# A change to a kernel

A Trainium2 kernel in raw Bass. Each change is traced through the code before it is run; then its result is given, and at the end why.

## The inputs

The reference program's inputs, by name, type and shape:

~~~text
x: float32 [6250, 128]
src: int32 [100000]
dst: int32 [100000]
edge_attr_16: float32 [100000, 16]
L0_gnn_Wq: float32 [128, 128]
L0_gnn_Wk: float32 [128, 128]
L0_gnn_Wv: float32 [128, 128]
L0_gnn_W0: float32 [128, 128]
L0_gnn_ln1_g: float32 [128]
L0_gnn_ln1_b: float32 [128]
L0_gnn_fc1_w: float32 [128, 512]
L0_gnn_fc1_b: float32 [512]
L0_gnn_fc2_w: float32 [512, 128]
L0_gnn_fc2_b: float32 [128]
L0_gnn_ln2_g: float32 [128]
L0_gnn_ln2_b: float32 [128]
L1_gnn_req_emb: float32 [1, 16]
L1_gnn_W1f: float32 [160, 128]
L1_gnn_b1f: float32 [128]
L1_gnn_W2f: float32 [128, 128]
L1_gnn_b2f: float32 [128]
L1_gnn_W1b: float32 [160, 128]
L1_gnn_b1b: float32 [128]
L1_gnn_W2b: float32 [128, 128]
L1_gnn_b2b: float32 [128]
L1_gnn_Wu: float32 [128, 128]
L1_gnn_bu: float32 [128]
L1_gnn_eps: float32 [1]
~~~

## The kernel

This version passes the check below. Parts that the changes do not touch are left out, as marked.

~~~python
from contextlib import ExitStack
import concourse.bass as bass
from concourse import mybir
F32 = mybir.dt.float32
BF16 = mybir.dt.bfloat16
I32 = mybir.dt.int32
ALU = mybir.AluOpType
ACT = mybir.ActivationFunctionType
AX_X = mybir.AxisListType.X
ds = bass.ds
P = 128
N = 6250
D = 128
E = 100000
H = 8
DH = D // H
FF = 512
FC = FF // P
EA = 16
HALF = E // 2
EPS = 1e-5
BIG = 1e30
NT = 125
TILES = N // NT
GRP = 5
GROUPS = TILES // GRP
# ... lines 27 to 30 left out
W = P
G = 14
CH = G * P
NW = N + W
PIECES = ((0, 4), (4, 3), (7, 4), (11, 3))
NP_ = len(PIECES)
PVA = 7
HW = H * G
RING = 4
# ... lines 40 to 44 left out
ITERS0 = -(-(NB0 + N // W - RING) // RING)
assert RING * ITERS0 + RING + 4 <= TE <= P
BLK = -(-HALF // CH)
NB = 2 * BLK
assert NB == NB0
BASE1 = BLK * CH
END1 = BASE1 + HALF
ALL1 = (NB + 1) * CH
ITERS1 = -(-(NB + N // W - RING) // RING)
assert RING * ITERS1 + RING + 4 <= TE <= P
EG = 7
KE = EG * EA
KR = KE - EA
EN = EG * D
NE = G // EG
MAGIC = 1.5 * 2 ** 23
FAR = 1e5
BASE = 8
EP, EQ = 125, 400
def gnn_kernel(nc, x, src, dst, ea, wq, wk, wv, w0, ln1g, ln1b, fc1w, fc1b, fc2w, fc2b, ln2g, ln2b,
               req, w1f, b1f, w2f, b2f, w1b, b1b, w2b, b2b, wu, bu, eps, out):
    with ExitStack() as ctx:
# ... lines 67 to 72 left out
        kv_tab = dram("kv_tab", (N, 2 * D), F32)
        q_tab = dram("q_tab", (NW, D), F32)
        y_tab = dram("y_tab", (2 * N, D), F32)
        d0 = dram("d0", (ALL0 + DC,), F32)
        i0 = dram("i0", (ALL0,), I32)
        d1 = dram("d1", (ALL1,), F32)
        i1 = dram("i1", (ALL1,), I32)
        ea1 = dram("ea1", (ALL1, EA), F32)
        firsts = [dram(f"first{l}", (NB,), F32) for l in range(2)]
        tabs = [dram(f"tab{l}", (TE, 5), I32) for l in range(2)]
        negs = [dram(f"neg{l}", (TE,), F32) for l in range(2)]
        ways = dram("ways", (TE, 2), F32)
        xs = sb("xs", [P, TILES * D])
# ... lines 86 to 90 left out
        w0_sb = sb("w0_sb", [P, D])
        fc1_sb = sb("fc1_sb", [P, FF])
        fc2_sb = sb("fc2_sb", [P, FC, D])
        fc1b_sb = sb("fc1b_sb", [P, FC])
        rows = sb("rows", [P, 5, D])
        w1x = sb("w1x", [P, 2 * D])
        w1blk = sb("w1blk", [KE + 1, 2 * EN])
        w2u = sb("w2u", [P, 3 * D])
        b2col = sb("b2col", [P, 2])
        bucol = sb("bucol", [P, 1])
        dbu = sb("dbu", [2, D])
        epsc = sb("epsc", [P, 1])
        eps_ln = sb("eps_ln", [P, 1])
        tab_sb = [sb(f"tab_sb{l}", [1, 5 * TE], I32) for l in range(2)]
        iters_sb = sb("iters_sb", [1, 4], I32)
# ... lines 106 to 109 left out
        eat = sb("eat", [P, 2 * G * EA])
        eaT = sb("eaT", [KE + 1, 2 * NE * P])
        mark = sb("mark", [P, 4])
        ARENA = 32864
        arena = sb("arena", [P, ARENA])
        top = [0]
        def carve(n, start=None):
            if start is not None:
                top[0] = start
            a = arena[:, top[0]:top[0] + n]
            top[0] += n
            assert top[0] <= ARENA, top[0]
            return a
# ... lines 123 to 128 left out
        idx = carve(RING * G).bitcast(I32)
# ... lines 130 to 151 left out
        w1r = carve(2 * D)[0:EA]
        reql = carve(KE + 1)[0:EA]
        b1row = carve(2 * D)[0:1]
        reql_one = carve(KE + 1)[0:1]
        w2wu = carve(4 * D)
        assert top[0] <= hot0 + 2 * CH
        xT = carve(2 * GRP * P, 0)
# ... lines 159 to 165 stand in the diff
        assert FW >= ALL0 + DC - 1 - E and FW >= BASE1 - HALF
        fill = carve(FW)
        carve(0, small)
        iota_r = carve(64)
        first = carve(NB + 2)
# ... lines 171 to 176 left out
        nTa = carve(GRP * NT, 0)
# ... lines 178 to 186 left out
        yst = carve(2 * GRP * 2 * D)
# ... lines 188 to 193 left out
        idx1 = carve(2 * G).bitcast(I32)
# ... lines 195 to 205 left out
        s_w = sem("s_w"); s_w2 = sem("s_w2"); s_w3 = sem("s_w3"); s_blk = sem("s_blk"); s_dst = sem("s_dst")
        s_x = [sem(f"s_x{k}") for k in range(GROUPS // 2)]
# ... lines 208 to 210 left out
        s_ca = sem("s_ca"); s_cv = sem("s_cv"); s_kvo = [sem(f"s_kvo{k}") for k in range(3)]
        s_pre = sem("s_pre"); s_d0 = sem("s_d0"); s_arr = sem("s_arr"); s_ea = sem("s_ea"); s_eac = sem("s_eac")
        s_first = [sem(f"s_first{l}") for l in range(2)]
        s_tab = sem("s_tab"); s_tabo = [sem(f"s_tabo{l}") for l in range(2)]
        s_tabi = [sem(f"s_tabi{l}") for l in range(2)]
        s_dv = sem("s_dv"); s_wq = sem("s_wq"); s_init = sem("s_init"); s_bank = sem("s_bank"); s_wu = sem("s_wu")
# ... lines 217 to 221 left out
        l_g = [[sem(f"l_g{u}_{k}") for k in range(NP_)] for u in range(RING)]
        l_hot = sem("l_hot"); l_sq = sem("l_sq"); l_hT = sem("l_hT"); l_q = sem("l_q"); l_prod = sem("l_prod")
        l_dif = sem("l_dif"); l_penl = sem("l_penl"); l_dcr = sem("l_dcr"); l_paq = sem("l_paq"); l_paqc = sem("l_paqc")
# ... lines 225 to 235 left out
        n_y = sem("n_y"); n_ys = sem("n_ys"); n_yo = sem("n_yo"); n_yfree = sem("n_yfree")
# ... lines 237 to 241 left out
        m_dcr = sem("m_dcr"); m_sel = sem("m_sel"); m_hot = sem("m_hot"); m_eTp = sem("m_eTp"); m_eT = sem("m_eT"); m_u = sem("m_u")
        m_hid = sem("m_hid"); m_con = sem("m_con"); m_agg = sem("m_agg"); m_acc = sem("m_acc")
        f_o = sem("f_o"); f_r = sem("f_r"); f_x = sem("f_x"); f_tp = sem("f_tp"); f_var = sem("f_var"); f_sd = sem("f_sd")
        f_out = sem("f_out"); f_dma = sem("f_dma")
        block = ctx.enter_context(nc.Block())
# ... lines 247 to 252 stand in the diff
        def bases(eng, *pairs):
            for s_, lag in pairs:
                eng.sem_inc(s_, BASE - lag)
        def counter(eng, name, start):
            c = eng.alloc_register(name)
            eng.reg_mov(c, start)
            return c
        def passes3(eng, one_pass):
            one_pass(0, None, None)
            one_pass(1, 0, None)
            with eng.Fori(0, GROUPS - 2) as i:
                one_pass(i + 2, i + 1, i)
            one_pass(None, GROUPS - 1, GROUPS - 2)
            one_pass(None, None, GROUPS - 1)
# ... lines 267 to 285 left out
        def _(sp):
            for k, w in enumerate((wq, wk, wv)):
                sp.dma_start(wqkv[:, k * D:(k + 1) * D], w).then_inc(s_w, 16)
            x_rows = x.rearrange("(p t) d -> p t d", t=TILES)
            span = 2 * GRP
            for k in range(GROUPS // 2):
                sp.dma_start(v3(xs[:, :], TILES)[0:NT, k * span:(k + 1) * span, :], x_rows[:, k * span:(k + 1) * span, :]).then_inc(s_x[k], 16)
                if k == 0:
                    sp.dma_start(v3(xs[:, :], TILES)[NT:P, :, :], x_rows[0:P - NT, :, :]).then_inc(s_xr, 16)
            one = lambda a: a.rearrange("(a n) -> a n", a=1)
            sp.wait_ge(s_pool, 3)
            sp.dma_start(one(d0[0:1]), fill[0:1, 0:1]).then_inc(s_d0, 16)
            sp.dma_start(one(d0[E + 1:ALL0 + DC]), fill[1:2, 0:ALL0 + DC - 1 - E]).then_inc(s_d0, 16)
            sp.wait_ge(s_pre, 1)
            sp.dma_start(d0[1:1 + E].rearrange("(h p c) -> p h c", h=2, c=EQ), v3(dstf, 2)[0:EP]).then_inc(s_d0, 16)
            sp.wait_ge(s_d0, 48)
            marks = lambda a: a[0:NB * CH].rearrange("(b c) -> b c", c=CH)[:, 0:1]
            sp.dma_start(firsts[0].rearrange("(b c) -> b c", c=1), marks(d0[1:1 + NB * CH]), allow_slow_non_contiguous=True).then_inc(s_first[0], 16)
            gap, tail = BASE1 - HALF, ALL1 - END1
            sp.dma_start(one(d1[HALF:BASE1]), fill[0:1, 0:gap]).then_inc(s_ea, 16)
            sp.dma_start(one(d1[END1:ALL1]), fill[0:1, 0:tail]).then_inc(s_ea, 16)
            for h, b in ((0, 0), (1, BASE1)):
                sp.dma_start(d1[b:b + HALF].rearrange("(p c) -> p c", c=EQ), v3(dstf, 2)[0:EP, h, :]).then_inc(s_ea, 16)
            sp.wait_ge(s_first[0], 16)
            spread = lambda l: sp.dma_start(first[:, 0:NB], firsts[l].rearrange("(a b) -> a b", a=1).to_broadcast([P, NB])).then_inc(s_first[l], 16)
            spread(0)
            sp.dma_start(one(i0[E:ALL0]), fill[2:3, 0:ALL0 - E].bitcast(I32)).then_inc(s_arr, 16)
            sp.dma_start(i0[0:E].rearrange("(h p c) -> p h c", h=2, c=EQ), v3(srci, 2)[0:EP]).then_inc(s_arr, 16)
            sp.dma_start(q_tab[N:NW, :].rearrange("(p a) f -> p (a f)", p=16), fill[4:20, 0:W * D // 16]).then_inc(s_arr, 16)
            sp.dma_start(one(i1[HALF:BASE1]), fill[2:3, 0:gap].bitcast(I32)).then_inc(s_ea, 16)
            sp.dma_start(one(i1[END1:ALL1]), fill[2:3, 0:tail].bitcast(I32)).then_inc(s_ea, 16)
            sp.dma_start(ea1[HALF:BASE1, :].rearrange("(p a) f -> p (a f)", p=16),
                         fill[4:20, 0:gap * EA // 16]).then_inc(s_ea, 16)
            sp.dma_start(ea1[END1:ALL1, :].rearrange("(p a) f -> p (a f)", p=16),
# ... lines 320 to 326 stand in the diff
                sp.dma_start(negs[l].rearrange("(p c) -> p c", c=1), tbe[0:TE, 5:6]).then_inc(s_tabo[l], 16)
                if l:
                    sp.dma_start(ways, tbe[0:TE, 7:9]).then_inc(s_tabo[l], 16)
            def load_table(l):
                sp.wait_ge(s_tabo[l], 32 + 16 * l)
                sp.dma_start(tab_sb[l][:, :], tabs[l].rearrange("(a e) f -> a (e f)", a=1)).then_inc(s_tabi[l], 16)
# ... lines 333 to 374 stand in the diff
                off = entry0(chunk, 0, NB * CH)
                sp.dma_start(v3(idx, RING)[:, r, :], by_lane(i0[ds(off, CH)])).then_inc(l_ix[r], 16)
            def load_heads(chunk, r):
                off = entry0(chunk, 0, NB * CH)
                sp.dma_start(v3(dcol, RING)[:, r, 0:G], by_lane(d0[ds(off, CH)])).then_inc(l_ld[r], 16)
                sp.dma_start(v3(dcol, RING)[:, r, G:DC], by_lane(d0[ds(off + G, CH)])[:, 0:2]).then_inc(l_ld[r], 16)
            def load_line(chunk):
                off = entry0(chunk, 0, NB * CH)
                sp.dma_start(dstb, d0[ds(off, DB)].rearrange("(a n) -> a n", a=1).to_broadcast([P, DB])).then_inc(l_db, 16)
# ... lines 384 to 389 stand in the diff
                u = r % 2
                if b_ is not None:
                    sp.wait_ge(s_d0, 48)
                    sp.wait_ge(l_dcr, picked)
                load_heads(new + 2, (r + 2) % RING)
                sp.wait_ge(s_arr, 16 * 3)
                sp.wait_ge(l_ml, ended)
                load_index(new + 4, r)
                sp.wait_ge(s_d0, 48)
                sp.wait_ge(l_hT, formed)
                load_line(new + 3)
                sp.wait_ge(s_arr, 16 * 3)
                sp.wait_ge(l_q, asked)
                load_queries(new + 3, 1 - u)
                for c in (ended, picked, formed):
                    sp.reg_add(c, c, 1)
                sp.reg_add(asked, asked, NP_)
                if r == RING - 1:
                    sp.reg_add(all_i, all_i, 16)
# ... lines 409 to 429 stand in the diff
            passes4(sp, sp_edges, n0, 4)
            for r in range(RING):
                sp.wait_ge(s_init, 3)
                sp.wait_ge(l_ix[r], all_i)
                sp.wait_ge(l_ld[r], all_d if r < 2 else all_f)
            sp.wait_ge(s_init, 3)
            sp.wait_ge(l_db, all_l)
            sp.wait_ge(l_qw[0], all_d)
            sp.wait_ge(l_qw[1], all_e)
            sp.sem_inc(l_over, 1)
# ... lines 440 to 449 stand in the diff
            sp.wait_ge(m_buf, 4)
            n1 = sp.value_load(iters_sb[0:1, 1:2], min_val=1, max_val=ITERS1)
            spent = counter(sp, "spent", BASE + NP_)
            copied = counter(sp, "copied", BASE + 1)
# ... lines 454 to 456 left out
            sp.sem_inc(f_dma, 32)
            eat_s = v3(eat, 2)
            def offset(chunk):
                return sp.value_load(tab_sb[1][0:1, ds(5 * chunk, 1)], min_val=0, max_val=NB * CH)
            def load_attr(chunk, u):
                off = offset(chunk)
                sp.dma_start(eat_s[:, u, :], ea1[ds(off, CH), :].rearrange("(p g) f -> p (g f)", g=G)).then_inc(m_at[u], 16)
            def load_edges(chunk, u):
                off = offset(chunk)
                sp.dma_start(v3(idx1, 2)[:, u, :], i1[ds(off, CH)].rearrange("(p g) -> p g", g=G)).then_inc(m_ix[u], 16)
                sp.dma_start(v3(dcol1, 2)[:, u, :], d1[ds(off, CH)].rearrange("(p g) -> p g", g=G)).then_inc(m_ld[u], 16)
# ... lines 468 to 472 left out
            def sp_msgs(r, new, a_, b_, c_):
                u = r % 2
                if new is not None:
# ... lines 476 to 480 left out
                    sp.reg_add(spent, spent, NP_)
                    sp.reg_add(prepared, prepared, 1)
                if c_ is not None:
                    base = sp.value_load(tab_sb[1][0:1, ds(5 * c_ + 1, 1)], min_val=0, max_val=N - W)
                    sp.wait_ge(f_out, made)
                    sp.wait_ge(f_dma, stored)
                    sp.dma_start(out[ds(base, W), :], v3(fout, 2)[:, 1 - u, :]).then_inc(f_dma, 16)
                    sp.reg_add(made, made, 1)
                    sp.reg_add(stored, stored, 16)
            load_attr(0, 0)
            load_attr(1, 1)
            load_edges(0, 0)
# ... lines 493 to 499 stand in the diff
            g = nc.gpsimd
            g.memset(ident[:, :], 0.0).then_inc(s_const, 1)
            g.memset(ones[:, :], 1.0).then_inc(s_const, 1)
            pool.wait_ge(s_const, 2)
# ... lines 504 to 511 left out
            pool.wait_ge(s_pool, 2)
            g.memset(fill[0:1, :], -1.0).then_inc(s_pool, 1)
            g.iota(iota_r, [[RING, 64]], base=0, channel_multiplier=0, allow_small_or_imprecise_dtypes=True).then_inc(s_pool, 1)
            g.memset(eat[:, :], 0.0)
            g.memset(eaT[:, :], 1.0)
# ... lines 517 to 522 stand in the diff
                pool.wait_ge(s_kvo[k], 32 * len(range(k, GROUPS, KVR)))
            pool.wait_ge(s_d0, 48)
            pool.wait_ge(s_arr, 16 * 3)
            pool.wait_ge(s_ea, 16 * 10)
            pool.wait_ge(s_tabi[0], 32)
            pool.sem_inc(s_init, 1)
            pool.wait_ge(s_init, 3)
            slot_free = counter(pool, "slot_free", BASE - RING + 1)
            landed = counter(pool, "landed", 16)
            n0 = pool.value_load(iters_sb[0:1, 0:1], min_val=1, max_val=ITERS0)
            kv_s = kv.rearrange("p (u g d) -> p u g d", u=RING, g=G)
            def gather_chunk(r):
                pool.wait_ge(s_init, 3)
                pool.wait_ge(l_ix[r], landed)
                pool.wait_ge(l_pvb, slot_free)
                for k, (s0, n) in enumerate(PIECES):
# ... lines 539 to 544 left out
            with pool.Fori(0, n0):
# ... lines 546 to 551 left out
            def pool_pass(new, mid, old):
                if new is not None:
                    pool.wait_ge(n_h1, new + 1)
                    g.tensor_tensor(v3(h1c[:, ds((new % 2) * (GRP * D), GRP * D)], GRP), v3(h1, GRP),
                                    rows[:, 2:3, :].to_broadcast([P, GRP, D]), ALU.add).then_inc(n_h1c, 1)
                if old is not None:
                    pool.wait_ge(n_xT, old + 1)
# ... lines 559 to 565 stand in the diff
            pool.wait_ge(s_tabi[1], 48)
            n1 = pool.value_load(iters_sb[0:1, 1:2], min_val=1, max_val=ITERS1)
            yg_s = yg.rearrange("p (u g d) -> p u g d", u=RING, g=G)
            def gather_edges(r):
                u = r % 2
# ... lines 571 to 573 left out
                for k, (s0, n) in enumerate(PIECES):
                    for t in range(s0, s0 + n):
                        g.indirect_dma_start(yg_s[:, r, t, :], None, y_tab,
# ... lines 577 to 586 left out
                gather_ring()
            pool.wait_ge(m_buf, 4)
            pool.wait_ge(m_ix[0], landed)
            pool.wait_ge(m_ix[1], landed)
            g.memset(mark[:, 1:2], 0.0)
# ... lines 592 to 626 stand in the diff
                    act_first(i + 1)
                if i >= KVR:
                    act.wait_ge(s_kvo[i % KVR], 32 * (i // KVR))
                for t in range(GRP):
                    j = i * GRP + t
# ... lines 632 to 637 stand in the diff
            a.activation(w1blk[KR:KE + 1, :].rearrange("p (k g d) -> p k g d", k=2, g=EG),
                         bank(1)[KR:KE + 1, 0:2 * D].rearrange("p (k d) -> p k d", k=2)[:, :, None, :].to_broadcast([KE + 1 - KR, 2, EG, D]),
                         ACT.Copy).then_inc(s_wcp, 1)
            act.wait_ge(s_wcp, 2)
            for k, w in enumerate((w1f, w1b)):
                act.dma_start(w1blk[KR:KE, (k + 1) * EN - D:(k + 1) * EN], w[D:D + EA, :]).then_inc(s_w3, 16)
# ... lines 644 to 646 left out
            act.wait_ge(s_init, 3)
            act.wait_ge(s_njc, 1)
            n0 = act.value_load(iters_sb[0:1, 0:1], min_val=1, max_val=ITERS0)
            bases(act, (l_penl, 0), (l_paqc, 0), (l_e, 0), (l_cur, 0), (l_avT, 0), (l_sq, 0))
# ... lines 651 to 655 left out
            asked = counter(act, "act_asked", BASE)
            contrib_s = contrib.rearrange("p (u g h w) -> p u g h w", u=2, g=G, h=H)
            def lane_masks(chunk, u, r):
# ... lines 659 to 662 left out
                a.activation(line, line, ACT.Square, bias=njc[:, ds(chunk, 1)]).then_inc(l_sq, 1)
                act.wait_ge(l_sq, plus2)
                if asked_from(chunk):
                    act.wait_ge(l_q, asked)
                a.activation(ucol[:, ds(chunk, 1)], line[:, CH - 1:CH], ACT.Relu, scale=-1.0, bias=1.0)
                a.activation(hotT.rearrange("n (u g e) -> n u g e", u=2, g=G)[:, u, :, :], line.rearrange("n (e g) -> n g e", g=G),
                             ACT.Relu, scale=-1.0, bias=1.0).then_inc(l_hT, 1)
# ... lines 670 to 672 left out
            def penalties(u, r):
# ... lines 674 to 676 left out
                a.activation(v3(penl, RING)[:, r, 0:HW].rearrange("p (h g) -> p h g", h=H)[:, :, 1:G],
                             steps[:, None, 1:G].to_broadcast([P, H, G - 1]), ACT.Copy, scale=-BIG).then_inc(l_penl, 1)
                act.reg_add(plus1, plus1, 1)
            def act_edges(r, new, a_, b_, c_, e_):
                u = r % 2
                if b_ is not None:
                    a.activation(v3(dcr, 2)[:, u, :], v3(dcol, RING)[:, (r + 2) % RING, 1:G + 1], ACT.Identity,
                                 bias=nj[0][:, ds(b_, 1)]).then_inc(l_dcr, 1)
                if c_ is not None:
                    a.activation(uc[:, 1 - u:2 - u], ucol[:, ds(c_, 1)], ACT.Copy)
                    act.wait_ge(l_agg, minus3)
                    a.activation(v3(cur, 2)[:, 1 - u, :], bank(5)[:, 0:RW], ACT.Copy).then_inc(l_cur, 1)
                if e_ is not None:
                    base = act.value_load(tab_sb[0][0:1, ds(5 * e_ + 1, 1)], min_val=0, max_val=N)
                    act.wait_ge(l_ra, minus4)
                    a.activation(nodes[:, ds(base, W)], bank(7)[:, 0:W], ACT.Copy).then_inc(l_avT, 1)
# ... lines 693 to 701 left out
                act.reg_add(asked, asked, NP_)
# ... lines 703 to 705 left out
            act.reg_mov(asked, BASE + NP_)
            passes4(act, act_edges, n0, 4)
# ... lines 708 to 712 left out
            def relu(new, c):
                act.wait_ge(n_f1, new * FC + (c + 1))
                a.activation(v3(ffT, FC)[:, c, :], bank(4 + 2 * (c % 2), 2)[:, 0:GRP * P], ACT.Relu,
                             bias=fc1b_sb[:, c:c + 1]).then_inc(n_f1s, 1)
# ... lines 717 to 720 left out
            def act_pass(new, mid, old):
# ... lines 722 to 744 left out
                if old is not None:
                    act.wait_ge(n_xTp, old + 2)
                    act.wait_ge(n_x1c, old + 1)
                    a.activation(nTx, bank(0, 2)[:, 0:GRP * P], ACT.Copy).then_inc(n_xT, 1)
                    act.wait_ge(n_y, old + 1)
                    act.wait_ge(n_yfree, old + 1)
# ... lines 751 to 757 stand in the diff
            n1 = act.value_load(iters_sb[0:1, 1:2], min_val=1, max_val=ITERS1)
            bases(act, (m_eT, 0), (m_con, 0), (m_dcr, 0), (m_sel, 0), (f_r, 0), (f_sd, 0))
            prev = counter(act, "act_prev", BASE - 1)
            older = counter(act, "act_older", BASE - 2)
            third = counter(act, "act_third", BASE + 3)
# ... lines 763 to 767 left out
            def act_rows(chunk, u, before):
                act.wait_ge(m_ld[u], landed_)
                act.wait_ge(m_hot, before)
                a.activation(dcr1, v3(dcol1, 2)[:, u, :], ACT.Identity, bias=nj[1][:, ds(chunk, 1)]).then_inc(m_dcr, 1)
                a.activation(v3(sel, 2)[:, u, :], way_sb[:, ds(chunk * 2, 2)], ACT.Copy).then_inc(m_sel, 1)
            def act_attr(u, made_):
                act.wait_ge(m_eTp, made_)
                a.activation(v3(eaT, 2)[0:KE, u, :], bank(4)[0:KE, 0:NE * P], ACT.Copy).then_inc(m_eT, 1)
# ... lines 776 to 780 left out
            def act_msgs(r, new, a_, b_, c_):
# ... lines 782 to 792 left out
                if b_ is not None:
# ... lines 794 to 796 left out
                    a.activation(outT, bank(4)[:, NE * P:NE * P + W], ACT.Relu, bias=bucol[:, :]).then_inc(f_r, 1)
# ... lines 798 to 812 left out
        def _(pe):
# ... lines 814 to 818 left out
            def pe_first(i):
# ... lines 820 to 822 left out
                for t in range(GRP):
                    j = i * GRP + t
                    last = tp(bank(0, 2)[:, t * P:t * P + NT], xs[0:NT, j * D:(j + 1) * D], ident[0:NT, 0:NT])
                last.then_inc(s_xTp, 1)
            pe_first(0)
            for i in range(GROUPS):
                if i + 1 < GROUPS:
                    pe_first(i + 1)
                pe.wait_ge(s_xT, i + 1)
                for t in range(GRP):
                    j = i * GRP + t
                    if j >= 6:
                        pe.wait_ge(*((s_cv, vecs(j - 6)) if j % 2 else (s_ca, acts(j - 6))))
                    mm(bank(2 + j % 6)[0:NT, 0:QKV], v3(xT, 2)[:, i % 2, t * P:t * P + NT], wqkv[:, :]).then_inc(s_kv, 1)
            pe.wait_ge(s_ca, acts(TILES - 1))
            pe.wait_ge(s_cv, vecs(TILES - 1))
            pe.wait_ge(s_w2, 16 * (9 + 6 + 5 + 2 * (EG - 1) + 3))
            pe.wait_ge(s_blk, 5)
            for k in range(2):
                last = tp(bank(0)[:, k * D:(k + 1) * D], w2wu[:, k * D:(k + 1) * D], ident[:, :])
            last.then_inc(s_wmm, 1)
            for k in range(2):
                mm(bank(1)[0:KE + 1, k * D:(k + 1) * D], reql[:, :], w1r[:, k * D:(k + 1) * D], start=True, stop=False)
                last = mm(bank(1)[0:KE + 1, k * D:(k + 1) * D], reql_one[:, :], b1row[:, k * D:(k + 1) * D], start=False, stop=True)
            last.then_inc(s_wmm, 1)
            pe.wait_ge(s_wcp, 1)
            for k in range(2):
                mm(bank(2)[:, k * D:(k + 1) * D], w2u[:, k * D:(k + 1) * D], w2wu[:, 2 * D:3 * D])
            mm(bank(3)[0:2, 0:D], b2col[:, :], w2wu[:, 2 * D:3 * D]).then_inc(s_wmm, 1)
            pe.wait_ge(s_init, 3)
            pe.wait_ge(s_wcp, 4)
            n0 = pe.value_load(iters_sb[0:1, 0:1], min_val=1, max_val=ITERS0)
# ... lines 855 to 859 left out
            bases(pe, (l_q, 0), (l_lr, 0), (l_cd, 0), (l_agg, 0), (l_ra, 0))
# ... lines 861 to 867 left out
            def queries(u, k, again):
                s0, n = PIECES[k]
                if k == 0:
                    pe.wait_ge(s_init, 3)
                    pe.wait_ge(l_qw[u], window)
                    pe.wait_ge(l_hT, plus1)
# ... lines 874 to 879 left out
                if k == NP_ - 1:
# ... lines 881 to 883 left out
            def pe_edges(r, new, a_, b_, c_, e_):
# ... lines 885 to 895 left out
                if a_ is not None:
                    pe.wait_ge(s_init, 3)
# ... lines 898 to 936 left out
            def pe_pass(new, mid, old):
# ... lines 938 to 947 left out
                if new is not None:
                    pe.wait_ge(n_aT, new + 1)
                    for t in range(GRP):
                        last = mm(bank(0, 2)[0:NT, t * D:(t + 1) * D], nTa[:, t * NT:(t + 1) * NT], w0_sb[:, :])
                    last.then_inc(n_emb, 1)
                if mid is not None:
# ... lines 954 to 958 left out
                    for t in range(GRP):
                        for c in range(FC):
                            last = mm(bank(2, 2)[:, t * D:(t + 1) * D], v3(ffT, FC)[:, c, t * P:(t + 1) * P], fc2_sb[:, c, :],
                                      start=(c == 0), stop=(c == FC - 1))
                    last.then_inc(n_f2, 1)
                if old is not None:
# ... lines 965 to 969 left out
                    for t in range(GRP):
                        last = mm(bank(4, 3)[:, t * 2 * D:(t + 1) * 2 * D], nTx[:, t * P:(t + 1) * P], w1x[:, :])
                    last.then_inc(n_y, 1)
            pe.sem_inc(n_xTp, 1)
            passes3(pe, pe_pass)
            pe.wait_ge(n_ys, GROUPS + 1)
# ... lines 976 to 978 left out
            pe.wait_ge(s_tabi[1], 48)
            n1 = pe.value_load(iters_sb[0:1, 1:2], min_val=1, max_val=ITERS1)
            bases(pe, (m_eTp, 0), (m_u, 0), (m_agg, 0), (f_o, 0), (f_tp, 0))
# ... lines 982 to 992 left out
            def attr_T(u):
                pe.wait_ge(m_at[u], landed_)
                for k in range(NE):
                    last = tp(bank(4)[0:KE, k * P:(k + 1) * P], eat_s[:, u, k * KE:(k + 1) * KE], ident[:, :])
                last.then_inc(m_eTp, 1)
            def attr(u, j, way):
                s0, n = PIECES[j]
                k, a0 = divmod(s0, EG)
                mm(bank(j)[:, 0:n * D], eaT_s[:, u, k * P:(k + 1) * P], w1blk[:, ds(way + a0 * D, n * D)]).then_inc(m_u, 1)
            def pe_msgs(r, new, a_, b_, c_):
                u = r % 2
                w = 1 - u
                if new is not None:
                    way = pe.value_load(tab_sb[1][0:1, ds(5 * (new + 1) + 3, 1)], min_val=0, max_val=EN)
# ... lines 1007 to 1009 left out
                    for k, (s0, n) in enumerate(PIECES):
# ... lines 1011 to 1013 left out
                        if k == NP_ - 1:
# ... lines 1015 to 1019 left out
                if a_ is not None:
                    base = pe.value_load(tab_sb[1][0:1, ds(5 * a_ + 1, 1)], min_val=0, max_val=N - W)
# ... lines 1022 to 1025 left out
                    mm(to, w2u[:, 0:D], acc1[:, ds(base, W)], start=True, stop=False)
                    mm(to, w2u[:, D:2 * D], acc1[:, ds(base + NW, W)], start=False, stop=False)
                    mm(to, w2u[:, 2 * D:3 * D], nodes[:, ds(base, W)], start=False, stop=False)
                    mm(to, dbu[:, :], deg[0:2, ds(base, W)], start=False, stop=True).then_inc(f_o, 1)
# ... lines 1030 to 1042 left out
            way = pe.value_load(tab_sb[1][0:1, 3:4], min_val=0, max_val=EN)
            pe.wait_ge(m_eT, now)
            for j in range(NP_):
# ... lines 1046 to 1052 left out
        def _(dve):
            v = nc.vector
            tt, ts = v.tensor_tensor, v.tensor_scalar
            link = linker(dve, s_dv)
            v.memset(ps[:, :], 0.0).then_inc(s_bank, 1)
            dve.wait_ge(s_w, 48)
            ts(wqkv[:, 0:D], wqkv[:, 0:D], DH ** -0.5, None, ALU.mult).then_inc(s_wq, 1)
            v.memset(w1blk[:, :], 0.0).then_inc(s_blk, 1)
            v.memset(reql[:, :], 0.0).then_inc(s_blk, 1)
# ... lines 1062 to 1068 stand in the diff
            def chunk_table(l):
                nv, rows_ = NB, TE
                dve.wait_ge(s_first[l], 32)
                v.memset(first[:, 0:1], 0.0)
                link(v.memset(first[:, NB:NB + 1], float(N - 1)))
                link(tt(nch[:, 0:nv], first[:, 1:nv + 1], first[:, 0:nv], ALU.subtract))
                link(ts(nch[:, 0:nv], nch[:, 0:nv], 1.0 / W, -0.5 * (W - 1) / W, ALU.mult, ALU.add))
                v.tensor_copy(spos[:, 0:nv], first[:, 0:nv])
                link(ts(nch[:, 0:nv], nch[:, 0:nv], MAGIC, None, ALU.add))
                link(ts(nch[:, 0:nv], nch[:, 0:nv], -MAGIC, 1.0, ALU.add, ALU.add))
                link(v.tensor_tensor_scan(cum[:, 0:nv], ones[:, 0:nv], nch[:, 0:nv], 0.0, op0=ALU.mult, op1=ALU.add))
                step = float(W)
                link(tt(nch[:, 0:nv], cum[:, 0:nv], nch[:, 0:nv], ALU.subtract))
                link(ts(nch[:, 0:nv], nch[:, 0:nv], -step, None, ALU.mult))
                link(tt(spos[:, 0:nv], spos[:, 0:nv], nch[:, 0:nv], ALU.add))
                link(ts(col[0:1, 0:1], cum[0:1, nv - 1:nv], -float(RING), None, ALU.add))
                link(ts(hotv[0:1, 0:64], iota_r[0:1, :], col[0:1, 0:1], 0.0, ALU.is_lt, ALU.add, accum_out=col[0:1, 1:2]))
                link(v.tensor_copy(iters_sb[0:1, l:l + 1], col[0:1, 1:2]))
# ... lines 1087 to 1089 left out
                link(ts(hotv[0:rows_, 0:nv], cum[0:rows_, 0:nv], k, 0.0, ALU.is_le, ALU.add, accum_out=which))
                link(ts(hotv[0:rows_, 0:nv], iota_row[0:rows_, 0:nv], which, None, ALU.is_equal))
                link(tt(hotv[0:rows_, 0:nv], hotv[0:rows_, 0:nv], spos[0:rows_, 0:nv], ALU.mult))
                link(v.tensor_reduce(off, hotv[0:rows_, 0:nv], AX_X, ALU.add))
                link(ts(tile, k, step, None, ALU.mult))
                link(tt(off, off, tile, ALU.add))
                end = (N, N - 1)[l]
                link(ts(below, which, float(nv), float(2 * E), ALU.is_ge, ALU.mult))
                link(tt(off, off, below, ALU.add))
                link(ts(off, off, float(end), None, ALU.min))
                entry = tbe[0:rows_, 0:5].bitcast(I32)
                if l:
                    link(ts(way, which, float(BLK), None, ALU.is_ge))
                    ts(entry[:, 0:1], which, float(CH), None, ALU.mult)
                    ts(entry[:, 1:2], off, float(N - W), None, ALU.min)
                    v.scalar_tensor_tensor(entry[:, 2:3], way, float(NW), off, ALU.mult, ALU.add)
                    v.tensor_copy(entry[:, 4:5], off)
                    ts(entry[:, 3:4], way, float(EN), None, ALU.mult)
                    ts(tbe[0:rows_, 5:6], off, -1.0, None, ALU.mult)
                    ts(tbe[0:rows_, 7:8], way, -1.0, 1.0, ALU.mult, ALU.add)
                    link(v.tensor_copy(tbe[0:rows_, 8:9], way))
                else:
                    ts(entry[:, 0:1], which, float(CH), None, ALU.mult)
                    v.tensor_copy(entry[:, 1:2], off)
                    ts(entry[:, 2:5], tbe[0:rows_, 10:13], 0.0, None, ALU.mult)
                    link(ts(tbe[0:rows_, 5:6], off, -1.0, None, ALU.mult))
                dve.sem_inc(s_tab, 1)
            kvst_s = kvst.rearrange("p (u t d) -> p u t d", u=KVR, t=GRP)
# ... lines 1118 to 1120 left out
            for i in range(GROUPS):
                if i >= KVR:
                    dve.wait_ge(s_kvo[i % KVR], 32 * (i // KVR))
                for t in range(GRP):
                    j = i * GRP + t
# ... lines 1126 to 1132 stand in the diff
                    chunk_table(1)
            bases(dve, (l_hot, 0), (l_prod, 0), (l_dif, 0), (l_paq, 0), (l_ml, 0), (l_xy, 0), (l_d, 0), (l_pva, 0), (l_pvb, 0), (l_av, 0))
            dve.wait_ge(s_tabi[0], 32)
            ts(njc[:, :], nj[0][:, :], iota_col[:, :], None, ALU.subtract).then_inc(s_njc, 1)
            dve.wait_ge(s_w2, 16 * (23 + 2 * (EG - 1)))
            link(ts(epsc[:, :], epsc[:, :], 1.0, None, ALU.add))
            ts(w2u[:, 2 * D:3 * D], w2wu[:, 2 * D:3 * D], epsc[:, :], None, ALU.mult).then_inc(s_wu, 1)
            dve.wait_ge(s_wu, 1)
            dve.wait_ge(s_init, 3)
            n0 = dve.value_load(iters_sb[0:1, 0:1], min_val=1, max_val=ITERS0)
# ... lines 1143 to 1159 left out
            def steps(u, r):
                dve.wait_ge(s_init, 3)
# ... lines 1162 to 1165 left out
            def lanes(r):
                dve.wait_ge(s_init, 3)
# ... lines 1168 to 1174 left out
            def scores(r, k):
# ... lines 1176 to 1179 left out
                tt(keys, v3(bank(k)[:, 0:n * D], n), keys, ALU.mult).then_inc(l_prod, 1)
# ... lines 1181 to 1183 left out
                if k == NP_ - 1:
# ... lines 1185 to 1209 left out
            def averages(u, r, c_):
                sums = cur_s[:, u, :].rearrange("p (h w) -> p h w", h=H)
                dve.wait_ge(l_cur, minus3)
                if not (type(c_) is int and c_ == 0):
                    dve.wait_ge(l_ra, minus4)
                    dve.wait_ge(l_avT, minus4)
                    link(stt(ctmp[0:1, :].rearrange("p (h w) -> p h w", h=H), bank(7)[0:1, W:W + RW].rearrange("p (h w) -> p h w", h=H),
                             hot_s[0:1, u, 0, 0:1], fac_s[0:1, r, :, None].to_broadcast([1, H, AW]), ALU.mult, ALU.mult))
                    link(tt(cur_s[0:1, u, :], cur_s[0:1, u, :], ctmp[0:1, :], ALU.add))
                link(ts(rden, sums[:, :, DH], 1e-9, None, ALU.add))
                link(v.reciprocal(rden, rden))
                tt(av.rearrange("p (h w) -> p h w", h=H), sums[:, :, 0:DH], rden[:, :, None].to_broadcast([P, H, DH]), ALU.mult).then_inc(l_av, 1)
            def masks(u):
                dve.wait_ge(l_dcr, minus2)
                tt(hot_s[:, u, :, :], iota_row[:, None, :].to_broadcast([P, G, P]), dcr_s[:, u, :, None].to_broadcast([P, G, P]),
                   ALU.is_equal).then_inc(l_hot, 1)
            def weighted(u, r):
                dve.wait_ge(l_e, minus2)
                for s0, s1, done in ((0, PVA, l_pva), (PVA, G, l_pvb)):
                    tt(contrib_s[:, u, s0:s1, :, 0:DH], kv_s[:, r, s0:s1, D:2 * D].rearrange("p g (h w) -> p g h w", h=H),
                       contrib_s[:, u, s0:s1, :, DH:AW].to_broadcast([P, s1 - s0, H, DH]), ALU.mult).then_inc(done, 1)
# ... lines 1231 to 1275 left out
            def scales(norm, done):
                link(v.reciprocal(norm[3], norm[2]))
                v.scalar_tensor_tensor(norm[4], v3(norm[1], GRP)[:, :, 0], -1.0, norm[3], ALU.mult, ALU.mult).then_inc(done, 1)
# ... lines 1279 to 1313 left out
            dve.wait_ge(n_y, GROUPS)
            dve.wait_ge(n_x1c, GROUPS + 1)
# ... lines 1316 to 1318 left out
            dve.wait_ge(s_tabi[1], 48)
# ... lines 1320 to 1347 left out
            def dve_msgs(r, new, a_, b_, c_):
# ... lines 1349 to 1361 left out
                if b_ is not None:
                    base = dve.value_load(tab_sb[1][0:1, ds(5 * b_ + 1, 1)], min_val=0, max_val=N - W)
                    dve.wait_ge(f_r, prev)
                    tt(outT, outT, nodes[:, ds(base, W)], ALU.add).then_inc(f_x, 1)
# ... lines 1366 to 1372 left out
                if c_ is not None:
# ... lines 1374 to 1376 left out
                    ts(v3(fout, 2)[:, w, :], bank(5)[:, 0:D], norm3[1][:, 0:1], norm3[3], ALU.subtract, ALU.mult).then_inc(f_out, 1)
# ... lines 1378 to 1404 left out
~~~

## The check

Each version is built for the chip and then run in the instruction-level simulator with its race detector on. The run must end, and the outputs must be finite and agree with the reference within bounds. A version can fail by a data race, a semaphore race, a deadlock, NaN or inf, wrong values, a read of memory that it has not written, or a refusal by the build. The simulator fills memory that was never written with NaN and refuses most reads of bytes that still belong to an earlier tile.

## Change 1, to the kernel above

~~~diff
--- before.py
+++ after.py
@@ -159,7 +159,7 @@
         KVR = 3
         kvst = carve(KVR * GRP * QKV)
         srci = carve(2 * EQ).bitcast(I32)
-        srcb = carve(EQ).bitcast(I32)
+        srcb = carve(2 * EQ).bitcast(I32)
         dsti = carve(2 * EQ).bitcast(I32)
         dstf = carve(2 * EQ)
         FW = 2304
@@ -247,6 +247,7 @@
         dst_halves = dst.rearrange("(h p c) -> p h c", h=2, c=EQ)
         src_halves = src.rearrange("(h p c) -> p h c", h=2, c=EQ)
         v3 = lambda a, b: a.rearrange("p (b c) -> p b c", b=b)
+        by_row = lambda t, a, n: t[0:N, :].rearrange("(p t) d -> p t d", t=TILES)[:, a:a + n, :]
         acts = lambda j: j // 2 + 1
         vecs = lambda j: (j + 1) // 2
         by_tile = lambda i: nodes[:, 0:N].rearrange("f (p t) -> f t p", t=TILES)[:, ds(i * GRP, GRP), :]
@@ -320,7 +321,7 @@
                          fill[4:20, 0:tail * EA // 16]).then_inc(s_ea, 16)
             sp.wait_ge(s_pre, 2)
             for h, b in ((0, 0), (1, BASE1)):
-                sp.dma_start(i1[b:b + HALF].rearrange("(p c) -> p c", c=EQ), (v3(srci, 2)[0:EP, 0, :], srcb[0:EP])[h]).then_inc(s_ea, 16)
+                sp.dma_start(i1[b:b + HALF].rearrange("(p c) -> p c", c=EQ), v3(srcb, 2)[0:EP, h, :]).then_inc(s_ea, 16)
             def store_table(l):
                 sp.wait_ge(s_tab, l + 1)
                 sp.dma_start(tabs[l], tbe[0:TE, 0:5].bitcast(I32)).then_inc(s_tabo[l], 16)
@@ -333,42 +334,12 @@
                 sp.dma_start(nj[l][:, :], negs[l].rearrange("(a e) -> a e", a=1).to_broadcast([P, TE])).then_inc(s_tabi[l], 16)
                 if l:
                     sp.dma_start(way_sb[:, :], ways.rearrange("(a e) f -> a (e f)", a=1).to_broadcast([P, 2 * TE])).then_inc(s_tabi[l], 16)
-            by_row = lambda t, a, n: t[0:N, :].rearrange("(p t) d -> p t d", t=TILES)[:, a:a + n, :]
             kvst_s = kvst.rearrange("p (u t d) -> p u t d", u=KVR, t=GRP)
             def store_rows(i):
                 u = i % KVR
                 sp.wait_ge(s_ca, acts(i * GRP + GRP - 1))
                 sp.wait_ge(s_cv, vecs(i * GRP + GRP - 1))
                 sp.dma_start(by_row(kv_tab, i * GRP, GRP), kvst_s[0:NT, u, :, D:QKV]).then_inc(s_kvo[u], 16)
-                sp.dma_start(by_row(q_tab, i * GRP, GRP), kvst_s[0:NT, u, :, 0:D]).then_inc(s_kvo[u], 16)
-            for i in range(GROUPS):
-                store_rows(i)
-                if i == 2:
-                    store_table(0)
-                    sp.wait_ge(s_ea, 16 * 10)
-                    sp.dma_start(firsts[1].rearrange("(b c) -> b c", c=1), marks(d1), allow_slow_non_contiguous=True).then_inc(s_first[1], 16)
-                if i == 3:
-                    load_table(0)
-                    sp.wait_ge(s_first[1], 16)
-                    spread(1)
-                if i == 7:
-                    store_table(1)
-                if i == 8:
-                    load_table(1)
-            sp.wait_ge(s_tabi[0], 32)
-            sp.wait_ge(s_arr, 16 * 3)
-            sp.wait_ge(s_d0, 48)
-            n0 = sp.value_load(iters_sb[0:1, 0:1], min_val=1, max_val=ITERS0)
-            bases(sp, (l_dcr, 0), (l_hT, 0))
-            ended = counter(sp, "ended", BASE + 1)
-            picked = counter(sp, "picked", BASE - 1)
-            formed = counter(sp, "formed", BASE + 3)
-            asked = counter(sp, "asked", BASE + 2 * NP_)
-            all_i = counter(sp, "all_i", 16)
-            all_d = counter(sp, "all_d", 32)
-            all_e = counter(sp, "all_e", 16)
-            all_f = counter(sp, "all_f", 0)
-            all_l = counter(sp, "all_l", 48)
             entry0 = lambda chunk, f, top_: sp.value_load(tab_sb[0][0:1, ds(5 * chunk + f, 1)], min_val=0, max_val=top_)
             by_lane = lambda a: a.rearrange("(p g) -> p g", g=G)
             def load_index(chunk, r):
@@ -384,6 +355,39 @@
             def load_queries(chunk, u):
                 base = entry0(chunk, 1, N)
                 sp.dma_start(v3(qwin, 2)[:, u, :], q_tab[ds(base, W), :]).then_inc(l_qw[u], 16)
+            def first_loads():
+                sp.wait_ge(s_tabi[0], 32)
+                sp.wait_ge(s_arr, 16 * 3)
+                sp.wait_ge(s_d0, 48)
+                for c in range(RING):
+                    load_index(c, c)
+                for c in range(2):
+                    load_heads(c, c)
+                load_line(0)
+            for i in range(GROUPS):
+                store_rows(i)
+                if i == 6:
+                    first_loads()
+                if i == 2:
+                    sp.wait_ge(s_ea, 16 * 10)
+                    sp.dma_start(firsts[1].rearrange("(b c) -> b c", c=1), marks(d1), allow_slow_non_contiguous=True).then_inc(s_first[1], 16)
+                if i == 4:
+                    store_table(0)
+                    sp.wait_ge(s_first[1], 16)
+                    spread(1)
+                if i == 5:
+                    load_table(0)
+            n0 = sp.value_load(iters_sb[0:1, 0:1], min_val=1, max_val=ITERS0)
+            bases(sp, (l_dcr, 0), (l_hT, 0))
+            ended = counter(sp, "ended", BASE + 1)
+            picked = counter(sp, "picked", BASE - 1)
+            formed = counter(sp, "formed", BASE + 3)
+            asked = counter(sp, "asked", BASE + 2 * NP_)
+            all_i = counter(sp, "all_i", 16)
+            all_d = counter(sp, "all_d", 32)
+            all_e = counter(sp, "all_e", 16)
+            all_f = counter(sp, "all_f", 0)
+            all_l = counter(sp, "all_l", 48)
             def sp_edges(r, new, a_, b_, c_, e_):
                 if new is None:
                     return
@@ -409,21 +413,18 @@
                     sp.reg_add(all_l, all_l, 64)
                     for c in (all_d, all_e, all_f):
                         sp.reg_add(c, c, 32)
-            for c in range(RING):
-                load_index(c, c)
-            for c in range(2):
-                load_heads(c, c)
-            load_line(0)
             for k in range(3):
                 sp.wait_ge(s_kvo[k], 32 * len(range(k, GROUPS, KVR)))
+            sp.sem_inc(s_init, 1)
             for c in range(2):
                 load_queries(c, c)
-            sp.sem_inc(s_init, 1)
             for c in range(2):
                 sp.wait_ge(l_hT, BASE + 1 + c)
                 load_line(c + 1)
             sp.wait_ge(l_q, BASE + NP_)
             load_queries(2, 0)
+            store_table(1)
+            load_table(1)
             for h in range(2):
                 sp.dma_start(ea1[h * BASE1:h * BASE1 + HALF, :].rearrange("(p c) f -> p (c f)", p=EP),
                              ea[h * HALF:(h + 1) * HALF, :].rearrange("(p c) f -> p (c f)", p=EP)).then_inc(s_eac, 16)
@@ -440,10 +441,9 @@
             sp.sem_inc(n_yfree, 2)
             with sp.Fori(0, GROUPS) as i:
                 sp.wait_ge(n_ys, i + 2)
-                for h in range(2):
-                    sp.dma_start(y_tab[h * N:(h + 1) * N, :].rearrange("(p t) d -> p t d", t=TILES)[:, ds(i * GRP, GRP), :],
-                                 v3(yst[:, ds((i % 2) * (GRP * 2 * D), GRP * 2 * D)], GRP)[0:NT, :, h * D:(h + 1) * D]).then_inc(n_yo, 16)
-                sp.wait_ge(n_yo, 32 * i + 32)
+                sp.dma_start(y_tab.rearrange("(p t w) d -> p t (w d)", t=TILES, w=2)[:, ds(i * GRP, GRP), :],
+                             v3(yst[:, ds((i % 2) * (GRP * 2 * D), GRP * 2 * D)], GRP)[0:NT, :, :]).then_inc(n_yo, 16)
+                sp.wait_ge(n_yo, 16 * i + 16)
                 sp.sem_inc(n_yfree, 1)
             sp.wait_ge(s_eac, 32)
             sp.wait_ge(s_tabi[1], 48)
@@ -493,7 +493,7 @@
             load_edges(1, 1)
             next_attr(2, 0)
             passes4(sp, sp_msgs, n1)
-            sp.wait_ge(n_yo, 32 * GROUPS)
+            sp.wait_ge(n_yo, 16 * GROUPS)
             sp.wait_ge(f_dma, stored)
         @block.gpsimd
         def _(pool):
@@ -517,6 +517,29 @@
             g.memset(xb, 0.0)
             g.memset(yb, -BIG)
             g.memset(penl, -BIG).then_inc(s_init, 1)
+            row = lambda t: t.rearrange("(a n) -> a n", a=1)
+            pool.dma_start(w0_sb[:, :], w0).then_inc(s_w2, 16)
+            pool.dma_start(fc1_sb[:, :], fc1w).then_inc(s_w2, 16)
+            pool.dma_start(fc2_sb[:, :, :], fc2w.rearrange("(c p) d -> p c d", p=P)).then_inc(s_w2, 16)
+            pool.dma_start(fc1b_sb[:, :], fc1b.rearrange("(c p) -> p c", p=P), allow_slow_non_contiguous=True).then_inc(s_w2, 16)
+            for k, t in enumerate((ln1g, ln1b, fc2b, ln2g, ln2b)):
+                pool.dma_start(rows[:, k, :], row(t).to_broadcast([P, D])).then_inc(s_w2, 16)
+            for k, (w, b) in enumerate(((w1f, b1f), (w1b, b1b))):
+                pool.dma_start(w1x[:, k * D:(k + 1) * D], w[0:D, :]).then_inc(s_w2, 16)
+                pool.dma_start(w1r[:, k * D:(k + 1) * D], w[D + EA:D + 2 * EA, :]).then_inc(s_w2, 16)
+                pool.dma_start(b1row[:, k * D:(k + 1) * D], row(b)).then_inc(s_w2, 16)
+            for k, w in enumerate((w2f, w2b, wu)):
+                pool.dma_start(w2wu[:, k * D:(k + 1) * D], w).then_inc(s_w2, 16)
+            pool.dma_start(bucol[:, :], bu.rearrange("(p a) -> p a", a=1)).then_inc(s_w2, 16)
+            pool.dma_start(epsc[:, :], row(eps).to_broadcast([P, 1])).then_inc(s_w2, 16)
+            pool.wait_ge(s_blk, 3)
+            for k, w in enumerate((w1f, w1b)):
+                for t in range(EG - 1):
+                    pool.dma_start(w1blk[t * EA:(t + 1) * EA, k * EN + t * D:k * EN + (t + 1) * D],
+                                  w[D:D + EA, :]).then_inc(s_w2, 16)
+            pool.dma_start(reql[:, KE:KE + 1], req.rearrange("a f -> f a"), allow_slow_non_contiguous=True).then_inc(s_w2, 16)
+            pool.dma_start(b2col[:, 0:1], b2f.rearrange("(p a) -> p a", a=1)).then_inc(s_w2, 16)
+            pool.dma_start(b2col[:, 1:2], b2b.rearrange("(p a) -> p a", a=1)).then_inc(s_w2, 16)
             pool.wait_ge(s_ca, acts(TILES - 1))
             pool.wait_ge(s_cv, vecs(TILES - 1))
             for k in range(KVR):
@@ -559,7 +582,7 @@
                     g.tensor_copy(by_tile(old), v3(nTx, GRP)[:, :, 0:NT]).then_inc(n_x1c, 1)
             pool.sem_inc(n_x1c, 1)
             passes3(pool, pool_pass)
-            pool.wait_ge(n_yo, 32 * GROUPS)
+            pool.wait_ge(n_yo, 16 * GROUPS)
             pool.wait_ge(m_buf, 4)
             pool.reg_mov(slot_free, BASE - RING + 1)
             pool.reg_mov(landed, 16)
@@ -592,35 +615,16 @@
         @block.scalar
         def _(act):
             a = nc.scalar
-            row = lambda t: t.rearrange("(a n) -> a n", a=1)
             act.dma_start(v3(dsti, 2)[0:EP], dst_halves).then_inc(s_dst, 16)
             act.dma_start(v3(srci, 2)[0:EP], src_halves).then_inc(s_dst, 16)
-            act.dma_start(w0_sb[:, :], w0).then_inc(s_w2, 16)
-            act.dma_start(fc1_sb[:, :], fc1w).then_inc(s_w2, 16)
-            act.dma_start(fc2_sb[:, :, :], fc2w.rearrange("(c p) d -> p c d", p=P)).then_inc(s_w2, 16)
-            act.dma_start(fc1b_sb[:, :], fc1b.rearrange("(c p) -> p c", p=P), allow_slow_non_contiguous=True).then_inc(s_w2, 16)
-            for k, t in enumerate((ln1g, ln1b, fc2b, ln2g, ln2b)):
-                act.dma_start(rows[:, k, :], row(t).to_broadcast([P, D])).then_inc(s_w2, 16)
-            for k, (w, b) in enumerate(((w1f, b1f), (w1b, b1b))):
-                act.dma_start(w1x[:, k * D:(k + 1) * D], w[0:D, :]).then_inc(s_w2, 16)
-                act.dma_start(w1r[:, k * D:(k + 1) * D], w[D + EA:D + 2 * EA, :]).then_inc(s_w2, 16)
-                act.dma_start(b1row[:, k * D:(k + 1) * D], row(b)).then_inc(s_w2, 16)
-            for k, w in enumerate((w2f, w2b, wu)):
-                act.dma_start(w2wu[:, k * D:(k + 1) * D], w).then_inc(s_w2, 16)
-            act.dma_start(bucol[:, :], bu.rearrange("(p a) -> p a", a=1)).then_inc(s_w2, 16)
-            act.dma_start(epsc[:, :], row(eps).to_broadcast([P, 1])).then_inc(s_w2, 16)
-            act.wait_ge(s_blk, 3)
-            for k, w in enumerate((w1f, w1b)):
-                for t in range(EG - 1):
-                    act.dma_start(w1blk[t * EA:(t + 1) * EA, k * EN + t * D:k * EN + (t + 1) * D],
-                                  w[D:D + EA, :]).then_inc(s_w2, 16)
-            act.dma_start(reql[:, KE:KE + 1], req.rearrange("a f -> f a"), allow_slow_non_contiguous=True).then_inc(s_w2, 16)
-            act.dma_start(b2col[:, 0:1], b2f.rearrange("(p a) -> p a", a=1)).then_inc(s_w2, 16)
-            act.dma_start(b2col[:, 1:2], b2b.rearrange("(p a) -> p a", a=1)).then_inc(s_w2, 16)
             kvst_s = kvst.rearrange("p (u t d) -> p u t d", u=KVR, t=GRP)
             def act_first(i):
                 act.wait_ge(s_xTp, i + 1)
                 a.activation(v3(xT, 2)[:, i % 2, :], bank(0, 2)[:, 0:GRP * P], ACT.Copy).then_inc(s_xT, 1)
+            def store_queries(i):
+                act.wait_ge(s_ca, acts(i * GRP + GRP - 1))
+                act.wait_ge(s_cv, vecs(i * GRP + GRP - 1))
+                act.dma_start(by_row(q_tab, i * GRP, GRP), kvst_s[0:NT, i % KVR, :, 0:D]).then_inc(s_kvo[i % KVR], 16)
             act_first(0)
             for i in range(GROUPS):
                 if i + 1 < GROUPS:
@@ -632,6 +636,9 @@
                     if j % 2 == 0:
                         act.wait_ge(s_kv, j + 1)
                         a.activation(kvst_s[0:NT, i % KVR, t, :], bank(2 + j % 6)[0:NT, 0:QKV], ACT.Copy).then_inc(s_ca, 1)
+                if i:
+                    store_queries(i - 1)
+            store_queries(GROUPS - 1)
             act.wait_ge(s_wmm, 1)
             a.activation(w2u[:, 0:2 * D], bank(0)[:, 0:2 * D], ACT.Copy).then_inc(s_wcp, 1)
             act.wait_ge(s_wmm, 2)
@@ -751,7 +758,7 @@
                     a.activation(yst[:, ds((old % 2) * (GRP * 2 * D), GRP * 2 * D)], bank(4, 3)[:, 0:GRP * 2 * D], ACT.Copy).then_inc(n_ys, 1)
             act.sem_inc(n_ys, 1)
             passes3(act, act_pass)
-            act.wait_ge(n_yo, 32 * GROUPS)
+            act.wait_ge(n_yo, 16 * GROUPS)
             a.activation(mark[:, 3:4], eps_ln[:, :], ACT.Copy).then_inc(m_buf, 1)
             act.wait_ge(m_buf, 4)
             act.wait_ge(s_tabi[1], 48)
@@ -1062,7 +1069,8 @@
             v.memset(b2col[:, :], 0.0).then_inc(s_blk, 1)
             dve.wait_ge(s_dst, 32)
             v.tensor_copy(dstf[0:EP], dsti[0:EP]).then_inc(s_pre, 1)
-            ts(srcb[0:EP], v3(srci, 2)[0:EP, 1, :], float(N), None, ALU.add).then_inc(s_pre, 1)
+            ts(v3(srcb, 2)[0:EP, 0, :], v3(srci, 2)[0:EP, 0, :], 2.0, None, ALU.mult).then_inc(s_pre, 1)
+            ts(v3(srcb, 2)[0:EP, 1, :], v3(srci, 2)[0:EP, 1, :], 2.0, 1.0, ALU.mult, ALU.add).then_inc(s_pre, 1)
             link(v.memset(reql_one[:, :], 0.0))
             v.memset(reql_one[:, KE:], 1.0).then_inc(s_blk, 1)
             v.memset(eps_ln[:, :], EPS).then_inc(s_blk, 1)
@@ -1126,7 +1134,7 @@
                     if j % 2:
                         dve.wait_ge(s_kv, j + 1)
                         v.tensor_copy(kvst_s[0:NT, i % KVR, t, :], bank(2 + j % 6)[0:NT, 0:QKV]).then_inc(s_cv, 1)
-                if i == 1:
+                if i == 3:
                     chunk_table(0)
                 if i == 6:
                     dve.wait_ge(s_tabo[0], 32)
~~~

### Trace

1. The hunks in order.
 - `srcb` grows from EQ to 2*EQ columns.
 - `by_row` moves to the shared helpers.
 - The i1 stores read `v3(srcb, 2)[0:EP, h, :]` for both halves.
 - SP no longer stores q rows, and the table and first ring loads move (`first_loads` at i == 6, table 0 at i == 4/5, table 1 after the query loads).
 - SP's `s_init` increment moves ahead of `load_queries`.
 - y_tab is stored interleaved, one DMA per group, so `n_yo` counts 16 per group on SP, Pool and ACT.
 - The weight DMAs move from ACT to Pool.
 - ACT stores q rows through `store_queries`.
 - DVE builds srcb with two `ts` calls, each incrementing `s_pre`.
 - `chunk_table(0)` moves from i == 1 to i == 3.

2. Space for srcb. The visible carves from 0 are xT 1280, kvst 3*5*384 = 5760, srci 800, srcb 800, dsti 800, dstf 800, fill 2304, which is 12544 of 32864 columns. The growth is 400 columns. What lies at `small` and in the lines left out cannot be compared. Overflow of the arena is excluded by the sum.

3. Values in srcb. y_tab has rows (p t w) with w = 2, so node n in direction h sits at row 2n + h. DVE writes 2*src for half 0 and 2*src + 1 for half 1. The largest value is 2*6249 + 1 = 12499 < 12500, exact in fp32. The yst group has columns t*2D + h*D, so `(w d)` matches the [NT, GRP, 2D] source. The layout change agrees with its indices.

4. Order of srcb. DVE's increments of `s_pre` are now three: `v.tensor_copy(dstf...)` makes 1, `ts(v3(srcb, 2)[0:EP, 0, :] ...)` makes 2, `ts(v3(srcb, 2)[0:EP, 1, :] ...)` makes 3. Before, the two increments were dstf and the whole srcb. SP's line stands in the diff as context: `sp.wait_ge(s_pre, 2)`, unchanged. Question: does 2 cover the read of half 1? For h = 0 the DMA reads columns 0:400, written by the op that made 2, so it is covered. For h = 1 the DMA reads columns 400:800, written by the op that makes 3. The wait passes while that op may still run or not have begun.

5. Could another edge close it? SP's waits before this point are `s_pool` 3 (incremented by Pool), `s_pre` 1, `s_d0` 48 and `s_first[0]` 16 (SP's own DMAs). None follows the third DVE op. SP's first wait on `s_cv` is in `store_rows`, after the i1 DMAs are issued. The elapsed time of the DMA chain (about 2 µs fixed each) makes it likely that the op has finished, but that is timing and not order. The Trainium skill's overview says engines run in parallel and are tied only by semaphores. The write of srcb half 1 by DVE and its read by the DMA queue are therefore unordered: a data race on EP x 400 words.

6. kvst slots with two storing engines. For i = 3, ACT and DVE wait `s_kvo[0]` >= 32: 16 from SP's kv store 0 and 16 from ACT's `store_queries(0)`, issued at the end of ACT's i = 1. Group 3's kv store cannot add to it early, since it needs group 3 computed, which sits behind the same wait. For i = 9 the need is 96: groups 0, 3, 6 give 32 each, and `store_queries(6)` is issued at i = 7. The totals for slots 0, 1, 2 are 128, 96, 96, as SP and Pool wait. No cycle and no borrowed increment there.

7. Table order. DVE runs `chunk_table(0)` after i = 3, needing `s_first[0]` 32 from `spread(0)`, issued before any group. SP at i = 4 waits `s_tab` 1, stores the table, then runs `spread(1)`, so the overwrite of `first` comes after the table has read it. At i = 5 `load_table(0)` waits `s_tabo[0]` 32. DVE at i = 6 waits the same 32 before `chunk_table(1)`, which needs `s_first[1]` 32 from i = 4. SP's i = 6 needs `store_rows(6)`, computed before that point. This chain ends.

8. `first_loads` at i == 6 writes idx, dcol and dstb while groups 7 to 9 still use xT and kvst, and `store_table(1)` reads tbe after the edge phase has begun. Whether those carves overlap depends on the arena lines left out; nothing can be said from the printed ones.

9. Queries. SP waits all `s_kvo` totals, then issues `load_queries`, which reads q_tab; ACT's q stores are in those totals. `s_init` is raised earlier, but PE's `queries` still waits `l_qw[u]`. That closes the query window.

10. Pool weight DMAs. `pool.wait_ge(s_blk, 3)` covers w1blk, reql and b2col memsets (1, 2, 3 in DVE order) before their DMAs. The count is 9 + 6 + 5 + 12 + 3 = 35, matching PE's wait. `row` is defined in Pool now, and ACT's remaining printed code does not use it. Pool issues them before its waits on `s_ca`; DVE's memsets need only `s_w` 48, so no loop forms.

11. `n_yo`. One DMA of 16 per group; SP waits 16*i + 16, and the end waits are 16*10 = 160 on SP, Pool and ACT. No printed wait still uses 32.

12. Weighing. The printed lines show one unordered pair on every schedule: DVE's second `ts` into srcb against SP's h = 1 DMA, because the wait stayed at 2 when the increments became 3. It comes early, before the first row store. The overlaps of step 8 are possible and later. The forecast is a data race report on srcb; the remaining doubt is that the third op finishes well before the DMA in simulated time.

Verdict before the run: it fails with a data race (chance of passing: 8 in 100).

### Result

The version failed with a data race.

~~~text
RaceCondition: Single-core race (core 0)
READ(arena) without proper synchronization with prior op WRITE(arena) which is DVE instruction #8, but this READ is only synchronized with DVE instructions through #7. The current op is SDMA packets on HWDGE queue of SP (qSPDynamicHW) engines 0,1,2,3,4 (#26 on engine 0).
Prior Instruction I-5571 : DVE TensorScalarPtr out=[dt.int32@arena_set+8240:[[32864, 125], [1, 400]]] in=[dt.int32@arena_set+7440:[[32864, 125], [1, 400]], 2, 1] op0=AluOpType.mult reverse0=False op1=AluOpType.add reverse1=False apply_transpose=False is_tensor_scalar_addr=False is_scalar_tensor_tensor=False is_tensor_tensor_scan=False negate_second_output=False  update:S[s_pre]++1
Current Instruction I-83 :  SP DMACopy out=[dt.int32@i1_set+50176:[[400, 125], [1, 400]]] in=[dt.int32@arena_set+8240:[[32864, 125], [1, 400]]] queue=qSPDynamicHW mode=Copy oob_is_err=True cce_op=AluOpType.bypass single_packet=False ant_dge_precooked=True  update:S[s_ea]+=16
~~~

## Trying a fix

Steps 4 and 5 found it: DVE instruction #8 is the second `ts`, writing `arena_set+8240`, half 1 of `srcb`; SP's h = 1 store to `i1_set+50176` is ordered only through #7. The unchanged `sp.wait_ge(s_pre, 2)` is at fault; the repair tried here counts 3.

~~~diff
--- before.py
+++ after.py
@@ -320,5 +320,5 @@
             sp.dma_start(ea1[END1:ALL1, :].rearrange("(p a) f -> p (a f)", p=16),
                          fill[4:20, 0:tail * EA // 16]).then_inc(s_ea, 16)
-            sp.wait_ge(s_pre, 2)
+            sp.wait_ge(s_pre, 3)
             for h, b in ((0, 0), (1, BASE1)):
                 sp.dma_start(i1[b:b + HALF].rearrange("(p c) -> p c", c=EQ), v3(srcb, 2)[0:EP, h, :]).then_inc(s_ea, 16)
~~~

The third increment is attached to the DVE op that writes half 1, so the wait for 3 covers both reads of `srcb`. DVE reaches that op after `s_dst` 32, which needs nothing from this SP wait, so no cycle forms. No space total changes. The remaining risk is a hidden second fault: the early writes of `first_loads`, or `store_table(1)` reading `tbe` late, over arena carves that are not printed. Chance of passing: 76 in 100.

The patched version passed the check.

The pass confirms that a count of 3 orders both `srcb` reads, that no deadlock follows, and that the check finds no second fault behind the first. The patched version was not run on a chip. The patch cures the fault and keeps the whole change; it gives up only the h = 0 store's chance to start before half 1 is written. No other printed wait on `s_pre` needs mending.

## Why change 1 failed

The deciding rule is in the architecture page of the Trainium skill: engines order each other only through semaphores, and unsynchronized access to shared memory is a real hazard. Before the change one DVE op made the second increment and wrote all of `srcb`, so a wait for 2 covered the read.

A late write would put stale words into i1 as gather indices. But SP first passes the `s_d0` and `s_first[0]` DMA waits, at about 2 µs fixed each, so on a chip the write has likely landed. Actual chip harm is unclear (not run).

The trace in hindsight. The forecast before the run was right. Steps 4 and 5 decided it, and both hold.

Recounted: srcb's start at 7840, 35 weight DMAs on `s_w2`, `s_kvo` totals 128, 96 and 96, and 160 on `n_yo`; all match.

Step 8 rested on left-out carves and stayed open. The patched version keeps that schedule, the Pool weight DMAs and the `y_tab` layout, and it passed as a whole, so the simulator found no fault in them there; no hunk was tested alone. Step 12's doubt, that an early finish of the op might let the check pass, is settled: the race detector reports the missing order, and elapsed time does not excuse it.

To carry over. When a change adds increments to a semaphore, as by splitting one producer instruction into several, recount the increments in program order and check that every waiter's value, or another wait before the read, covers the last part it reads.
